# A change to a kernel

A Trainium2 kernel in Tile. Each change is traced through the code before it is run; then its result is given, and at the end why.

## The inputs

From the reference program:

~~~python
kernel_name = 'mk_adj_preln_d2_adj_256_2c36fb'
~~~

The reference program's inputs, by name, type and shape:

~~~text
x: float32 [16, 1024, 256]
adj: int32 [16, 1024, 1024]
L0_gnn_gamma1: float32 [256]
L0_gnn_beta1: float32 [256]
L0_gnn_gamma2: float32 [256]
L0_gnn_beta2: float32 [256]
L0_gnn_W1: float32 [256, 1024]
L0_gnn_b1: float32 [1024]
L0_gnn_W2: float32 [1024, 256]
L0_gnn_b2: float32 [256]
L1_gnn_W: float32 [256, 256]
L1_gnn_a_1: float32 [256, 1]
L1_gnn_a_2: float32 [256, 1]
L1_gnn_a_12: float32 [256, 256]
L1_gnn_W_1: float32 [256, 256]
L1_gnn_W_2: float32 [256, 256]
~~~

## The kernel

This version passes the check below. Parts that the changes do not touch are left out, as marked.

~~~python
import math
from contextlib import ExitStack
import concourse.bass as bass
import concourse.tile as tile
from concourse import mybir
from concourse.masks import make_identity
from concourse._compat import with_exitstack
F32 = mybir.dt.float32
BF16 = mybir.dt.bfloat16
FP8 = mybir.dt.float8e5
I32 = mybir.dt.int32
AF = mybir.ActivationFunctionType
ALU = mybir.AluOpType
P = 128
# ... lines 15 to 20 stand in the diff
    ctx: ExitStack,
    tc: tile.TileContext,
    x: bass.AP,
    adj: bass.AP,
    gamma1: bass.AP,
    beta1: bass.AP,
    gamma2: bass.AP,
    beta2: bass.AP,
    W1: bass.AP,
    b1: bass.AP,
    W2: bass.AP,
    b2: bass.AP,
    W: bass.AP,
    a_1: bass.AP,
    a_2: bass.AP,
    a_12: bass.AP,
    W_1: bass.AP,
    W_2: bass.AP,
    out: bass.AP,
):
    nc = tc.nc
    B, N, D = x.shape
    DFF = W1.shape[1]
    H, HD = 8, D // 8
    SLOT = 64
    NT = N // P
    NPAIR = H // 2
    DC = D // P
    FC = DFF // P
    QW = 512
    NQH = N // QW
    TPH = QW // P
    SCALE = 1.0 / math.sqrt(HD)
    const = ctx.enter_context(tc.tile_pool(name="const", bufs=1))
    xp = ctx.enter_context(tc.tile_pool(name="xp", bufs=2))
    adjp = ctx.enter_context(tc.tile_pool(name="adjp", bufs=2))
    mqp = ctx.enter_context(tc.tile_pool(name="mqp", bufs=NT + 2))
    mkp = ctx.enter_context(tc.tile_pool(name="mkp", bufs=NT))
    bigp = ctx.enter_context(tc.tile_pool(name="bigp", bufs=3))
    midp = ctx.enter_context(tc.tile_pool(name="midp", bufs=5))
    rowp = ctx.enter_context(tc.tile_pool(name="rowp", bufs=5))
    tmpp = ctx.enter_context(tc.tile_pool(name="tmpp", bufs=2))
    smallp = ctx.enter_context(tc.tile_pool(name="smallp", bufs=3))
    psc = ctx.enter_context(tc.tile_pool(name="psc", bufs=3, space=bass.MemoryType.PSUM))
    psm = ctx.enter_context(tc.tile_pool(name="psm", bufs=2, space=bass.MemoryType.PSUM))
    def sc_tile(name):
        return psc.tile([P, 2, QW], F32, tag="sc", name=name)
    def ps_tile(shape, name, dtype=F32):
        return psm.tile(shape, dtype, tag="ps", name=name)
    def load_x():
        xt = xp.tile([P, NT, D], F32, tag="x", name=f"x_{b}")
# ... lines 72 to 74 left out
        a = adjp.tile([P, N], I32, tag="adj", name=f"adj_{b}_{t}")
        nc.sync.dma_start(a, adj[bass.ds(bi, 1), t * P : (t + 1) * P, :].rearrange("o p k -> p (o k)"))
        m = mqp.tile([P, N], BF16, tag="mq", name=f"mq_{b}_{t}")
        nc.vector.tensor_scalar(m, a, 0.0, NEG, op0=ALU.is_le, op1=ALU.mult)
        return m
    ident = const.tile([P, P], F32, name="ident")
# ... lines 81 to 87 left out
        nc.scalar.dma_start(t, bass.AP(tensor=src.tensor, offset=src.offset, ap=[[0, P], [1, D]]))
# ... lines 89 to 91 left out
        nc.scalar.dma_start(t, bass.AP(tensor=src.tensor, offset=src.offset, ap=[[1, P], [P, n]]))
# ... lines 93 to 104 left out
    a1c = columns(a_1, DC, "a1c")
    a2c = columns(a_2, DC, "a2c")
    w1 = weight(W1, "w1")
    w2 = weight(W2, "w2")
    wl = weight(W, "wl")
    wa = weight(a_12, "wa")
    wo1 = weight(W_1, "wo1")
    wo2 = weight(W_2, "wo2")
    def norm_stats(src, nt, name):
        st = smallp.tile([P, nt, nc.vector.BN_STATS_DIM], F32, tag="st", name=f"st_{name}")
        mv = smallp.tile([P, nt, nc.vector.BN_AGGR_DIM], F32, tag="mv", name=f"mv_{name}")
        for t in range(nt):
            nc.vector.bn_stats(st[:, t, :], src[:, t, :])
            nc.vector.bn_aggr(mv[:, t, :], st[:, t, :])
        ve = smallp.tile([P, nt], F32, tag="ve", name=f"ve_{name}")
        nc.vector.tensor_scalar_add(ve, mv[:, :, 1], EPS)
        rs = smallp.tile([P, nt], F32, tag="rs", name=f"rs_{name}")
        nc.gpsimd.tensor_tensor(rs, ve, mhalf[:, :nt], op=ALU.pow)
        return mv, rs
    def normalize(dst, src, mv, rs, t):
        nc.vector.tensor_scalar(
            dst, src, mv[:, t, 0:1], rs[:, t : t + 1], op0=ALU.subtract, op1=ALU.mult
        )
    b = 0
    with tc.For_i(0, B, 1) as bi:
        xt = load_x()
        mq = [load_mask(t) for t in range(NT)]
        mv, rs = norm_stats(xt, NT, f"a{b}")
        h = midp.tile([P, NT, D], F32, tag="mid", name=f"h_{b}")
# ... lines 134 to 136 left out
        va = bigp.tile([P, NT, H, SLOT], F32, tag="big", name=f"va_{b}")
        nc.gpsimd.memset(va[:, :, :, HD:], 0.0)
        nc.gpsimd.memset(va[:, :, :, HD : HD + 1], 1.0)
        mv, rs = norm_stats(h, NT, f"b{b}")
        kT = bigp.tile([P, NPAIR, N], F32, tag="big", name=f"kT_{b}")
        for t in range(NT):
            nrm = tmpp.tile([P, D], F32, tag="w1", bufs=4, name=f"nrm_{b}_{t}")
# ... lines 144 to 194 left out
        mk = []
        for kt in range(NT):
# ... lines 197 to 199 left out
            m = mkp.tile([P, N], BF16, tag="mk", name=f"mk_{b}_{kt}")
# ... lines 201 to 241 left out
            rl = smallp.tile([P, TPH, 2], F32, tag="rl", name=f"rl_{b}_{pr}_{qh}")
            nc.vector.reciprocal(rl, pt[:, :, :, HD])
            ot = tmpp.tile([P, TPH, 2, HD], F32, tag="w1", bufs=4, name=f"ot_{b}_{pr}_{qh}")
# ... lines 245 to 250 left out
        before = None
# ... lines 252 to 257 left out
        mv, rs = norm_stats(h, NT, f"c{b}")
        for qh in range(NQH):
            y = rowp.tile([P, TPH, D], F32, tag="row", name=f"y_{b}_{qh}")
            yT = midp.tile([P, DC, QW], F32, tag="mid", name=f"yT_{b}_{qh}")
# ... lines 262 to 305 left out
        mv, rs = norm_stats(xt, NT, f"d{b}")
        fT = midp.tile([P, DC, N], F32, tag="mid", name=f"fT_{b}")
        for qh in range(NQH):
# ... lines 309 to 318 left out
        hT = midp.tile([P, DC, N], F32, tag="mid", name=f"hT_{b}")
        tT = midp.tile([P, DC, N], F32, tag="mid", name=f"tT_{b}")
        def project(dst, wt, src, name, bias=None):
            for oc in range(DC):
                pp = sc_tile(f"{name}_{b}_{oc}")
                for dc in range(DC):
                    for qh in range(NQH):
                        nc.tensor.matmul(
                            pp[:, qh, :],
                            wt[:, dc, oc * P : (oc + 1) * P],
                            src[:, dc, qh * QW : (qh + 1) * QW],
                            start=(dc == 0),
                            stop=(dc == DC - 1),
                        )
                pf = pp.rearrange("p c q -> p (c q)")
                if bias is None:
                    nc.scalar.copy(dst[:, oc, :], pf)
                else:
                    nc.vector.tensor_scalar_add(dst[:, oc, :], pf, bias[:, oc : oc + 1])
# ... lines 338 to 351 left out
        gw = midp.tile([P, NT, D], F32, tag="mid", name=f"gw_{b}")
        for t0 in range(0, NT, 2):
            pg = ps_tile([P, 2, D], f"pg_{b}_{t0}")
# ... lines 355 to 364 left out
        def logits(t):
            lp = sc_tile(f"lg_{b}_{t}")
            for dc in range(DC):
                for c in range(NQH):
                    nc.tensor.matmul(
                        lp[:, c, :],
                        tT[:, dc, t * P : (t + 1) * P],
                        hT[:, dc, c * QW : (c + 1) * QW],
                        start=(dc == 0),
                        stop=(dc == DC - 1),
                    )
            e = rowp.tile([P, N], F32, tag="row", name=f"e1_{b}_{t}")
            nc.scalar.activation(
                e, lp.rearrange("p c k -> p (c k)"), AF.Identity, bias=ay[:, t : t + 1]
            )
            m1 = smallp.tile([P, 3], F32, tag="m1", name=f"m1_{b}_{t}")
            nc.vector.tensor_tensor_reduce(
                e, e, mq[t], 1.0, -3.0e38, op0=ALU.add, op1=ALU.max, accum_out=m1[:, 0:1]
            )
            nc.vector.scalar_tensor_tensor(e, e, ALPHA, e, op0=ALU.mult, op1=ALU.max)
            nc.vector.scalar_tensor_tensor(
                m1[:, 1:2], m1[:, 0:1], ALPHA, m1[:, 0:1], op0=ALU.mult, op1=ALU.max
            )
            nc.vector.tensor_scalar_mul(m1[:, 2:3], m1[:, 1:2], -1.0)
            l1 = smallp.tile([P, 2], F32, tag="l1", name=f"l1_{b}_{t}")
            nc.scalar.activation(e, e, AF.Exp, bias=m1[:, 2:3], accum_out=l1[:, 0:1])
            nc.vector.reciprocal(l1[:, 1:2], l1[:, 0:1])
            return e, l1
        def attend(t, e, l1):
# ... lines 394 to 396 left out
            pT = rowp.tile([P, NT, P], F32, tag="row", name=f"pT_{b}_{t}")
# ... lines 398 to 408 left out
            z = tmpp.tile([P, D], F32, tag="w1", bufs=4, name=f"z_{b}_{t}")
            nc.scalar.copy(z, pf)
            pa = ps_tile([P, D], f"pa_{b}_{t}")
# ... lines 412 to 416 left out
            en = tmpp.tile([P, D], F32, tag="w1", bufs=4, name=f"en_{b}_{t}")
# ... lines 418 to 423 left out
        before = None
        for t in range(NT):
            e, l1 = logits(t)
            if before is not None:
                attend(*before)
            before = (t, e, l1)
        attend(*before)
@with_exitstack
def fast_path(
    ctx: ExitStack,
    tc: tile.TileContext,
    x: bass.AP,
    adj: bass.AP,
    gamma1: bass.AP,
    beta1: bass.AP,
    gamma2: bass.AP,
    beta2: bass.AP,
    W1: bass.AP,
    b1: bass.AP,
    W2: bass.AP,
    b2: bass.AP,
    W: bass.AP,
    a_1: bass.AP,
    a_2: bass.AP,
    a_12: bass.AP,
# ... lines 449 to 454 stand in the diff
    DFF = W1.shape[1]
    H, HD = 8, D // 8
    GH = 4
    NG = H // GH
    NT = N // P
    DC = D // P
    FC = DFF // P
    QW = 512
    NQH = N // QW
    TPH = QW // P
    CW = 256
    NCH = N // CW
    TPC = CW // P
    SCALE = 1.0 / math.sqrt(HD)
    pool = lambda name, bufs, **kw: ctx.enter_context(tc.tile_pool(name=name, bufs=bufs, **kw))
    const = pool("const", 1)
# ... lines 471 to 483 stand in the diff
    pso = pool("pso", 1, space=bass.MemoryType.PSUM)
    psm = pool("psm", 3, space=bass.MemoryType.PSUM)
    def ps_tile(shape, name, dtype=F32):
        return psm.tile(shape, dtype, tag="ps", name=name)
    def fetch_mask(b, t, tag):
        halves = []
        for c in range(0, N, QW):
            a = adjp.tile([P, QW], I32, tag=f"adj{tag}", name=f"adj_{tag}_{b}_{t}_{c}")
            nc.sync.dma_start(a, adj[b, t * P : (t + 1) * P, c : c + QW])
            halves.append(a)
        return b, t, tag, halves
    def convert_mask(b, t, tag, halves, absent):
        m = mqp.tile([P, N], BF16, tag=tag, name=f"{tag}_{b}_{t}")
        for i, a in enumerate(halves):
            nc.vector.tensor_scalar(
                m[:, i * QW : (i + 1) * QW], a, 0.0, absent, op0=ALU.is_le, op1=ALU.mult
            )
        return m
    ident = const.tile([P, P], F32, name="ident")
    make_identity(nc, ident)
    identb = const.tile([P, P], BF16, name="identb")
    nc.vector.tensor_copy(identb, ident)
    ones = const.tile([P, HD], F32, name="ones")
# ... lines 507 to 511 left out
    def broadcast_row(src, name):
        t = const.tile([P, D], F32, name=name)
        nc.scalar.dma_start(t, bass.AP(tensor=src.tensor, offset=src.offset, ap=[[0, P], [1, D]]))
        return t
    def columns(src, n, name):
        t = const.tile([P, n], F32, name=name)
        nc.scalar.dma_start(t, bass.AP(tensor=src.tensor, offset=src.offset, ap=[[1, P], [P, n]]))
        return t
    def weight(src, name, pad=0):
        k, n = src.shape
        t = const.tile([P, k // P, n + pad], F32, name=name)
        nc.scalar.dma_start(t[:, :, :n], src.rearrange("(c p) n -> p c n", p=P))
        return t
    g1 = broadcast_row(gamma1, "g1")
    be1 = broadcast_row(beta1, "be1")
# ... lines 527 to 530 left out
    a1c = columns(a_1, DC, "a1c")
    a2c = columns(a_2, DC, "a2c")
    w1 = weight(W1, "w1")
    w2 = weight(W2, "w2")
# ... lines 535 to 541 stand in the diff
        return t
    def transposed(src, name):
        dst = ep.tile([P, DC, D], F32, tag="e", name=name)
        for oc in range(DC):
            pt = ps_tile([P, DC, P], f"p_{name}_{oc}")
            for ic in range(DC):
                nc.tensor.transpose(pt[:, ic, :], src[:, ic, oc * P : (oc + 1) * P], ident)
            nc.vector.tensor_copy(dst[:, oc, :], pt.rearrange("p c q -> p (c q)"))
        return dst
    def product(dst, lhs, rhs, n, name):
        for oc in range(DC):
            pp = ps_tile([P, n], f"p_{name}_{oc}")
            for kc in range(DC):
                nc.tensor.matmul(
                    pp,
                    lhs[:, kc, oc * P : (oc + 1) * P],
                    rhs[:, kc, :n],
                    start=(kc == 0),
                    stop=(kc == DC - 1),
# ... lines 561 to 572 stand in the diff
        st = smallp.tile([P, nt, nc.vector.BN_STATS_DIM], F32, tag="st", name=f"st_{name}")
        mv = smallp.tile([P, nt, nc.vector.BN_AGGR_DIM], F32, tag="mv", name=f"mv_{name}")
        for t in range(nt):
            nc.vector.bn_stats(st[:, t, :], srcs[t])
            nc.vector.bn_aggr(mv[:, t, :], st[:, t, :])
        ve = smallp.tile([P, nt], F32, tag="ve", name=f"ve_{name}")
        nc.vector.tensor_scalar_add(ve, mv[:, :, 1], EPS)
        rs = smallp.tile([P, nt], F32, tag="rs", name=f"rs_{name}")
        nc.gpsimd.tensor_tensor(rs, ve, mhalf[:, :nt], op=ALU.pow)
        return mv, rs
    def normalize(dst, src, mv, rs, t):
        nc.vector.tensor_scalar(
            dst, src, mv[:, t, 0:1], rs[:, t : t + 1], op0=ALU.subtract, op1=ALU.mult
        )
    clock = [0.0]
    deferred = []
    def defer(us, f):
        deferred.append((clock[0] + us, len(deferred), f))
        return clock[0] + us
    def run_deferred(until=0.0):
        while True:
            due = [d for d in deferred if d[0] <= max(until, clock[0])]
            if not due:
                return
            d = min(due, key=lambda d: d[:2])
            deferred.remove(d)
            d[2]()
    hs = {}
    def prologue(b, st):
        h = hs[b] = hp.tile([P, NT, D], F32, tag="h", name=f"h_{b}")
        va = st["va"] = vp.tile([P, NT, D], F32, tag="va", name=f"va_{b}")
        kT = st["kT"] = vp.tile([P, NG, N], F32, tag="kT", name=f"kT_{b}")
        stats = {}
        def load(i):
            ts = slice(i * TPC, (i + 1) * TPC)
            nc.sync.dma_start(
                h[:, ts, :], x[b, i * CW : (i + 1) * CW, :].rearrange("(t p) d -> p t d", p=P)
            )
        def measure(i, which):
            stats[which, i] = norm_stats(
                [h[:, i * TPC + j, :] for j in range(TPC)], f"{which}{b}_{i}"
            )
        def rectify(i):
            mv, rs = stats["a", i]
            nm = smallp.tile([P, TPC], F32, tag="nm", name=f"nm_{b}_{i}")
            nc.vector.scalar_tensor_tensor(
                nm, mv[:, :, 0], -1.0, rs, op0=ALU.mult, op1=ALU.mult
            )
            for j in range(TPC):
                t = i * TPC + j
                nc.scalar.activation(
                    h[:, t, :], h[:, t, :], AF.Relu, bias=nm[:, j : j + 1], scale=rs[:, j : j + 1]
                )
        def value(i):
            mv, rs = stats["b", i]
            for j in range(TPC):
                t = i * TPC + j
                nrm = tmpp.tile([P, D], F32, tag="w1", bufs=4, name=f"nrm_{b}_{t}")
                normalize(nrm, h[:, t, :], mv, rs, j)
# ... lines 632 to 643 stand in the diff
            rectify,
            lambda i: measure(i, "b"),
            value,
            turn,
        ]
        for k in range(NCH + len(steps) - 1):
            for n in reversed(range(len(steps))):
                if 0 <= k - n < NCH:
                    steps[n](k - n)
# ... lines 653 to 662 stand in the diff
            yield
            pt = ps_tile([P, NT, P], f"ptm_{b}_{qh}_{i}", BF16)
            for kt in range(NT):
                nc.tensor.transpose(pt[:, kt, :], mq[:, kt * P : (kt + 1) * P], identb)
            nc.scalar.copy(m[:, :, i * P : (i + 1) * P], pt, saturate=False)
            clock[0] += 0.5
            if i + 1 < TPH:
# ... lines 670 to 676 stand in the diff
            nc.tensor.matmul(
                den[j * HD : (j + 1) * HD, :], ones, acc[j // 2][:, j % 2, :], start=True, stop=True
            )
        ds = tmpp.tile([P, QW], F32, tag="w2", bufs=3, name=f"ds_{b}_{g}_{qh}")
        nc.scalar.copy(ds, den)
        totalled.append((b, qh, g, ds, os))
    def finish(b, qh, g, ds, os):
        h = hs[b]
        pts = []
        for n, c in (("ds", ds), ("os", os)):
            pt = ps_tile([P, TPH, P], f"pt{n}_{b}_{g}_{qh}")
            for t in range(TPH):
                nc.tensor.transpose(pt[:, t, :], c[:, t * P : (t + 1) * P], ident)
            pts.append(pt.rearrange("p t (j d) -> p t j d", d=HD))
        rl = smallp.tile([P, TPH, GH], F32, tag="rl", name=f"rl_{b}_{g}_{qh}")
        nc.vector.reciprocal(rl, pts[0][:, :, :, 0])
        ot = tmpp.tile([P, TPH, GH, HD], F32, tag="w2", bufs=3, name=f"ot_{b}_{g}_{qh}")
        nc.vector.tensor_mul(ot, pts[1], rl.unsqueeze(3).to_broadcast([P, TPH, GH, HD]))
        ho = h[:, qh * TPH : (qh + 1) * TPH, g * P : (g + 1) * P]
        nc.gpsimd.tensor_add(ho, ho, ot.rearrange("p t j d -> p t (j d)"))
    def attention(b, st):
        va, kT = st["va"], st["kT"]
        def scores(qh, g, kt):
            qs = slice(qh * QW, (qh + 1) * QW)
            sc = psc.tile([P, GH, QW], F32, tag="sc", name=f"s_{b}_{g}_{qh}_{kt}")
            for j in range(GH):
                r = slice(j * HD, (j + 1) * HD)
                nc.tensor.matmul(
                    sc[:, j, :],
                    kT[r, g, kt * P : (kt + 1) * P],
                    kT[r, g, qs],
                    start=True,
                    stop=True,
                )
# ... lines 711 to 717 stand in the diff
            return es
        acc = {}
        def weigh(qh, g, kt, es):
            if kt == 0:
                acc[g, qh] = pso.tile([P, QW], F32, tag="o", name=f"o_{b}_{g}_{qh}")
            o = acc[g, qh]
            for j in range(GH):
                nc.tensor.matmul(
                    o[j * HD : (j + 1) * HD, :],
                    va[:, kt, (g * GH + j) * HD : (g * GH + j + 1) * HD],
                    es[j // 2][:, j % 2, :],
# ... lines 729 to 731 left out
            if kt == NT - 1:
                c = tmpp.tile([P, QW], F32, tag="w2", bufs=3, name=f"os_{b}_{g}_{qh}")
                nc.vector.tensor_copy(c, o)
# ... lines 735 to 772 stand in the diff
            xt.append(xbp.tile([P, D], F32, tag="xb", name=f"xb_{b}_{t}"))
            nc.sync.dma_start(xt[t], x[b, t * P : (t + 1) * P, :])
# ... lines 775 to 798 stand in the diff
                    yT[:, dc, :],
                    pt[:, dc, :],
                    g2[:, dc : dc + 1],
                    be2[:, dc : dc + 1],
                    op0=ALU.mult,
                    op1=ALU.add,
                )
            return yT
        def expand(c, yT):
            hid = midp.tile([P, FC, CW], F32, tag="mid", name=f"hid_{b}_{c}")
            for f0 in range(0, FC, 2):
                ph = ps_tile([P, 2, CW], f"ph_{b}_{c}_{f0}")
                for i in range(2):
                    for dc in range(DC):
                        nc.tensor.matmul(
                            ph[:, i, :],
                            w1[:, dc, (f0 + i) * P : (f0 + i + 1) * P],
# ... lines 816 to 827 left out
        def contract(c, hid):
            hid, ready = hid
            run_deferred(ready)
            for i in range(TPC):
                t = c * TPC + i
                po = ps_tile([P, D], f"po_{b}_{t}")
# ... lines 834 to 841 left out
                nc.vector.tensor_add(xt[t], po, xt[t])
                yield 3.5, True
        ft, ready1 = {}, {}
        def prepare1(c):
            mv, rs = norm_stats(xt[c * TPC : (c + 1) * TPC], f"d{b}_{c}")
            def apply():
# ... lines 848 to 854 stand in the diff
            for i in range(TPC):
                for dc in range(DC):
                    nc.tensor.transpose(
# ... lines 858 to 865 stand in the diff
                    wm[:, dc, oc * P : (oc + 1) * P],
                    fT[:, dc, qh * QW : (qh + 1) * QW],
                    start=(dc == 0),
# ... lines 869 to 877 stand in the diff
                    pg,
                    fT[:, dc, t * P : (t + 1) * P],
                    wo2[:, dc, :],
# ... lines 881 to 926 stand in the diff
            for dc in range(DC):
                nc.tensor.matmul(
                    pf,
                    fT[:, dc, t * P : (t + 1) * P],
                    wo1[:, dc, :],
                    start=(dc == 0),
                    stop=(dc == DC - 1),
# ... lines 934 to 972 stand in the diff
        yield 0.5, True
        prepare1(0)
        yield from contract(1, hid[1])
        hid[3] = yield from expand(3, yT[3])
        prepare1(1)
        yield from contract(2, hid[2])
        fT = midp.tile([P, DC, N], F32, tag="mid", name=f"fT_{b}")
        turn1(0, fT)
        yield 0.5, True
        prepare1(2)
        po = contract(3, hid[3])
        yield next(po)
# ... lines 985 to 1038 stand in the diff
            yield start + (end - start) * (i + 1) / n
    states = [{} for _ in range(B + 1)]
# ... lines 1041 to 1054 stand in the diff
                except StopIteration as end:
                    tail = end.value
# ... lines 1057 to 1078 stand in the diff
        places[i] = next(streams[i], None)
# ... lines 1080 to 1085 stand in the diff
            tc.add_manual_dep(
                i,
                last[i.engine],
                mybir.DependencyInfo(mybir.DependencyClass.NoSync, mybir.DependencyReason.DATA),
                reason="order",
            )
        last[i.engine] = i.name
BOUND = 72.0
# ... lines 1094 to 1121 stand in the diff
    "L1_gnn_W", "L1_gnn_a_1", "L1_gnn_a_2", "L1_gnn_a_12", "L1_gnn_W_1", "L1_gnn_W_2",
]
def kernel(**inputs):
    import numpy as _np
    import concourse.bacc as _bacc
    import concourse.tile as _tile
    from concourse import mybir as _mybir
    from concourse.bass_utils import run_bass_kernel_spmd as _run
    nc = _bacc.Bacc("TRN2", target_bir_lowering=False, num_devices=1)
    arrays, args = {}, []
    for name in _INS:
        a = _np.ascontiguousarray(inputs[name])
        arrays[f"in_{name}_dram"] = a
        args.append(nc.dram_tensor(f"in_{name}_dram", a.shape, _mybir.dt.from_np(a.dtype), kind="ExternalInput").ap())
    shape = inputs["x"].shape
    args.append(nc.dram_tensor("out_0_dram", shape, _mybir.dt.float32, kind="ExternalOutput").ap())
    with _tile.TileContext(nc) as tc:
        kernel_body(tc, *args)
    r = _run(nc, [arrays], core_ids=[0])
    return r.results[0]["out_0_dram"]
~~~

## The check

Each version is built for the chip and then run in the instruction-level simulator with its race detector on. The run must end, and the outputs must be finite and agree with the reference within bounds. A version can fail by a data race, a semaphore race, a deadlock, NaN or inf, wrong values, a read of memory that it has not written, or a refusal by the build. The simulator fills memory that was never written with NaN and refuses most reads of bytes that still belong to an earlier tile. Tile gives a tile its slot at its first write; tiles of one tag take their slots in the order in which the code first writes them, while other ready work may be reordered; a deadlock over slots is found when the kernel is built. The race detector takes semaphore waits and drains, with what follows from them, as order. Queue order serves between TensorE's matmuls and transposes, except in the row-tile case below; on another engine it does not order a compute instruction's write after an earlier compute instruction's read, whatever the distance. It also counts as data races, when nothing orders them, two engines on one PSUM bank and 32-partition quadrant, reads included; two matmuls from different row tiles of one tiling mode into one bank and quadrant; and two Pool instructions in which different Q7 cores both read or both write the same 16 partitions, the cores being counted from each operand's start partition. A wait on an engine's compute instruction covers its earlier compute instructions. Most reads of SBUF or PSUM bytes last written under another tensor's name are refused, padding included.

## Change 1, to the kernel above

~~~diff
--- before.py
+++ after.py
@@ -15,6 +15,9 @@
 EPS = 1e-5
 NEG = -(2.0**53)
 NEG8 = -57344.0
+SHIFT = 32.0
+DEN_MIN = 1.0e-24
+DEN_MAX = 1.0e36
 ALPHA = 0.2
 @with_exitstack
 def general_path(
@@ -449,6 +452,7 @@
     W_1: bass.AP,
     W_2: bass.AP,
     out: bass.AP,
+    redo: bass.AP,
 ):
     nc = tc.nc
     B, N, D = x.shape
@@ -471,13 +475,13 @@
     xbp = pool("xbp", NT + 2)
     adjp = pool("adjp", 2)
     mqp = pool("mqp", 2)
-    mkp = pool("mkp", 2)
+    mkp = pool("mkp", 4)
     hp = pool("hp", 2)
     vp = pool("vp", 2)
     midp = pool("midp", 3)
-    ep = pool("ep", 4)
+    ep = pool("ep", 5)
     accp = pool("accp", 2)
-    lp1 = pool("lp1", 2)
+    lp1 = pool("lp1", 6)
     tmpp = pool("tmpp", 2)
     smallp = pool("smallp", 3)
     psc = pool("psc", 1, space=bass.MemoryType.PSUM)
@@ -535,7 +539,12 @@
     wo1 = weight(W_1, "wo1")
     wo2 = weight(W_2, "wo2", pad=2)
     wm = const.tile([P, DC, D], F32, name="wm")
-    w_a1 = const.tile([P, DC], F32, name="w_a1")
+    w_a2 = const.tile([P, DC], F32, name="w_a2")
+    shift = const.tile([P, 1], F32, name="shift")
+    nc.gpsimd.memset(shift, -SHIFT)
+    gw = const.tile([P, NT, D + 2], F32, name="gw")
+    nc.gpsimd.memset(gw[:, :, D + 1 : D + 2], 1.0)
+    dens = const.tile([P, B * NT], F32, name="dens")
     def staged(src, name):
         t = ep.tile([P, DC, D], F32, tag="e", name=name)
         nc.scalar.dma_start(t, src.rearrange("(c p) n -> p c n", p=P))
@@ -561,12 +570,11 @@
                 )
             nc.vector.tensor_copy(dst[:, oc, :], pp)
     wT = transposed(staged(W, "wl"), "wT")
-    waT = transposed(staged(a_12, "wa"), "waT")
     wb = ep.tile([P, DC, D], F32, tag="e", name="wb")
-    product(wb, waT, wT, D, "wb")
+    product(wb, staged(a_12, "wa"), wT, D, "wb")
     product(wm, wT, wb, D, "wm")
-    product(w_a1.unsqueeze(2), wT, a1c.unsqueeze(2), 1, "w_a1")
-    product(wo2[:, :, D : D + 1], wT, a2c.unsqueeze(2), 1, "w_a2")
+    product(w_a2.unsqueeze(2), wT, a2c.unsqueeze(2), 1, "w_a2")
+    product(wo2[:, :, D : D + 1], wT, a1c.unsqueeze(2), 1, "w_a1")
     nc.gpsimd.memset(wo2[:, :, D + 1 : D + 2], 0.0)
     def norm_stats(srcs, name):
         nt = len(srcs)
@@ -632,12 +640,13 @@
                 nc.gpsimd.tensor_mul(nrm, nrm, g1)
                 nc.gpsimd.tensor_add(va[:, t, :], nrm, be1)
         def turn(i):
-            for j in range(TPC):
-                t = i * TPC + j
-                pt = ps_tile([P, NG, P], f"ptk_{b}_{t}")
-                for g in range(NG):
-                    nc.tensor.transpose(pt[:, g, :], va[:, t, g * P : (g + 1) * P], ident)
-                nc.scalar.copy(kT[:, :, t * P : (t + 1) * P], pt)
+            pt = ps_tile([P, NG, CW], f"ptk_{b}_{i}")
+            for g in range(NG):
+                for j in range(TPC):
+                    nc.tensor.transpose(
+                        pt[:, g, j * P : (j + 1) * P], va[:, i * TPC + j, g * P : (g + 1) * P], ident
+                    )
+            nc.scalar.copy(kT[:, :, i * CW : (i + 1) * CW], pt)
         steps = [
             load,
             lambda i: measure(i, "a"),
@@ -653,10 +662,10 @@
             clock[0] += 0.9 * (k >= 5)
             yield
     def turn_masks(b, qh, st):
-        m = st[qh] = mkp.tile([P, NT, QW], FP8, tag="mk", name=f"mk_{b}_{qh}")
         ts = list(range(qh * TPH, (qh + 1) * TPH))
         raw = fetch_mask(b, ts[0], "a")
         yield
+        m = st[qh] = mkp.tile([P, NT, QW], FP8, tag="mk", name=f"mk_{b}_{qh}")
         mq = convert_mask(*raw, NEG8)
         raw = fetch_mask(b, ts[1], "a")
         for i in range(TPH):
@@ -670,7 +679,7 @@
                 mq = convert_mask(*raw, NEG8)
             if i + 2 < TPH:
                 raw = fetch_mask(b, ts[i + 2], "a")
-    scored, weighed, totalled = [], [], []
+    scored, weighed, summed, totalled = [], [], [], []
     def total(b, qh, g, os, acc):
         den = ps_tile([P, QW], f"den_{b}_{g}_{qh}")
         for j in range(GH):
@@ -711,7 +720,10 @@
             mb = st[qh][:, kt, :].unsqueeze(1).to_broadcast([P, 2, QW])
             es = []
             for i in range(2):
-                e = ep.tile([P, 2, QW], F32, tag="e", name=f"e_{b}_{g}_{qh}_{kt}_{i}")
+                if kt == 0:
+                    e = accp.tile([P, 2, QW], F32, tag=f"acc{i}", name=f"acc_{b}_{g}_{qh}_{i}")
+                else:
+                    e = ep.tile([P, 2, QW], F32, tag="e", name=f"e_{b}_{g}_{qh}_{kt}_{i}")
                 nc.vector.tensor_tensor(e, sc[:, 2 * i : 2 * i + 2, :], mb, op=ALU.add)
                 nc.scalar.activation(e, e, AF.Exp, scale=SCALE)
                 es.append(e)
@@ -735,38 +747,47 @@
                 weighed.append((b, qh, g, c, sums[g, qh]))
         sums = {}
         def add_up(qh, g, kt, es):
-            if kt == 0:
-                sums[g, qh] = [
-                    accp.tile([P, 2, QW], F32, tag=f"acc{i}", name=f"acc_{b}_{g}_{qh}_{i}")
-                    for i in range(2)
-                ]
             for e, a in zip(es, sums[g, qh]):
-                nc.gpsimd.dma_start(a, e, accum_op=ALU.bypass if kt == 0 else ALU.add)
+                nc.gpsimd.dma_start(a, e, accum_op=ALU.add)
         units = [(qh, g, kt) for qh in range(NQH) for g in range(NG) for kt in range(NT)]
         for u in units:
             es = scores(*u)
             go_on()
-            ready = defer(4.0, lambda u=u, es=es: add_up(*u, es))
-            scored.append((ready, weigh, (*u, es)))
+            qh, g, kt = u
+            if kt == 0:
+                sums[g, qh] = es
+            else:
+                defer(3.0, lambda u=u, es=es: add_up(*u, es))
+            scored.append((weigh, (*u, es)))
             yield
     def go_on():
-        was_weighed, was_totalled = weighed[:], totalled[:]
-        weighed.clear()
-        totalled.clear()
+        was_weighed, was_summed, was_totalled = weighed[:], summed[:], totalled[:]
+        for l in (weighed, summed, totalled):
+            l.clear()
         if scored:
-            ready, f, args = scored.pop()
-            run_deferred(ready)
+            f, args = scored.pop()
             f(*args)
-        for args in was_weighed:
+        summed.extend(was_weighed)
+        for args in was_summed:
             total(*args)
         for args in was_totalled:
             finish(*args)
         clock[0] += 2.0
     def close_attention():
-        for _ in range(3):
+        for _ in range(4):
             go_on()
             yield
-    def rest(b, tail):
+    def prepare(b, st, c):
+        h = hs[b]
+        ts = range(c * TPC, (c + 1) * TPC)
+        mv, rs = norm_stats([h[:, t, :] for t in ts], f"c{b}_{c}")
+        def apply():
+            y = tmpp.tile([P, TPC, D], F32, tag="y", name=f"y_{b}_{c}")
+            for i, t in enumerate(ts):
+                normalize(y[:, i, :], h[:, t, :], mv, rs, i)
+            st["y", c] = y, None
+        st["y", c] = None, defer(3.0, apply)
+    def rest(b, st, tail):
         h = hs[b]
         xt = []
         for t in range(NT):
@@ -775,24 +796,18 @@
         def add_residuals(t):
             nc.gpsimd.tensor_add(h[:, t, :], h[:, t, :], b2r)
             nc.gpsimd.tensor_add(xt[t], xt[t], h[:, t, :])
-        y, ready = {}, {}
-        def prepare(c):
-            ts = range(c * TPC, (c + 1) * TPC)
-            mv, rs = norm_stats([h[:, t, :] for t in ts], f"c{b}_{c}")
-            def apply():
-                y[c] = tmpp.tile([P, TPC, D], F32, tag="y", name=f"y_{b}_{c}")
-                for i, t in enumerate(ts):
-                    normalize(y[c][:, i, :], h[:, t, :], mv, rs, i)
-                    defer(4.0 * i + 2.0, lambda t=t: add_residuals(t))
-            ready[c] = defer(3.0, apply)
         def turn(c):
-            run_deferred(ready[c])
+            if st["y", c][1] is not None:
+                run_deferred(st["y", c][1])
+            y = st["y", c][0]
+            for i in range(TPC):
+                defer(4.0 * i + 2.0, lambda t=c * TPC + i: add_residuals(t))
             yT = tmpp.tile([P, DC, CW], F32, tag="yT", name=f"yT_{b}_{c}")
             pt = ps_tile([P, DC, CW], f"pty_{b}_{c}")
             for dc in range(DC):
                 for i in range(TPC):
                     nc.tensor.transpose(
-                        pt[:, dc, i * P : (i + 1) * P], y[c][:, i, dc * P : (dc + 1) * P], ident
+                        pt[:, dc, i * P : (i + 1) * P], y[:, i, dc * P : (dc + 1) * P], ident
                     )
             for dc in range(DC):
                 nc.vector.tensor_scalar(
@@ -848,7 +863,7 @@
                 ft[c] = tmpp.tile([P, TPC, D], F32, tag="y", name=f"ft_{b}_{c}")
                 for i in range(TPC):
                     normalize(ft[c][:, i, :], xt[c * TPC + i], mv, rs, i)
-            ready1[c] = defer(3.0, apply)
+            ready1[c] = defer(5.0, apply)
         def turn1(c, fT):
             run_deferred(ready1[c])
             pt = ps_tile([P, DC, CW], f"ptf_{b}_{c}")
@@ -858,8 +873,8 @@
                         pt[:, dc, i * P : (i + 1) * P], ft[c][:, i, dc * P : (dc + 1) * P], ident
                     )
             nc.scalar.activation(fT[:, :, c * CW : (c + 1) * CW], pt, AF.Relu)
-        def project(qh, oc, fT, tT):
-            pp = ps_tile([P, QW], f"ptT_{b}_{oc}_{qh}")
+        def project(qh, oc, fT, uT):
+            pp = ps_tile([P, QW], f"puT_{b}_{oc}_{qh}")
             for dc in range(DC):
                 nc.tensor.matmul(
                     pp,
@@ -869,9 +884,9 @@
                     stop=(dc == DC - 1),
                 )
             nc.scalar.activation(
-                tT[:, oc, qh * QW : (qh + 1) * QW], pp, AF.Identity, bias=w_a1[:, oc : oc + 1]
-            )
-        def values(t, fT, gw):
+                uT[:, oc, qh * QW : (qh + 1) * QW], pp, AF.Identity, bias=w_a2[:, oc : oc + 1]
+            )
+        def values(t, fT):
             pg = ps_tile([P, D + 2], f"pg_{b}_{t}")
             for dc in range(DC):
                 nc.tensor.matmul(
@@ -881,46 +896,29 @@
                     start=(dc == 0),
                     stop=(dc == DC - 1),
                 )
-            (nc.vector.tensor_copy if t % 2 else nc.scalar.copy)(gw[:, t, :], pg)
-        def logits(t, c, e):
-            lg = ps_tile([P, QW], f"lg_{b}_{t}_{c}")
-            for dc in range(DC):
-                nc.tensor.matmul(
-                    lg,
-                    tT[:, dc, t * P : (t + 1) * P],
-                    fT[:, dc, c * QW : (c + 1) * QW],
-                    start=(dc == 0),
-                    stop=(dc == DC - 1),
-                )
-            nc.scalar.activation(
-                e[:, c * QW : (c + 1) * QW], lg, AF.Identity, bias=gw[:, t, D : D + 1]
-            )
-        def soften(t, e, mq):
-            m1 = smallp.tile([P, 3], F32, tag="m1", name=f"m1_{b}_{t}")
-            l1 = smallp.tile([P, 2], F32, tag="l1", name=f"l1_{b}_{t}")
-            def mask():
-                nc.vector.tensor_tensor_reduce(
-                    e, e, mq, 1.0, -3.0e38, op0=ALU.add, op1=ALU.max, accum_out=m1[:, 0:1]
-                )
-                nc.vector.scalar_tensor_tensor(e, e, ALPHA, e, op0=ALU.mult, op1=ALU.max)
+            (nc.vector.tensor_copy if t % 2 else nc.scalar.copy)(gw[:, t, : D + 1], pg[:, : D + 1])
+        def weights(c, i):
+            lg = ps_tile([P, 2, CW], f"lg_{b}_{c}_{i}")
+            for j in range(2):
+                for dc in range(DC):
+                    nc.tensor.matmul(
+                        lg[:, j, :],
+                        uT[:, dc, (2 * i + j) * P : (2 * i + j + 1) * P],
+                        fT[:, dc, c * CW : (c + 1) * CW],
+                        start=(dc == 0),
+                        stop=(dc == DC - 1),
+                    )
+            e = lp1.tile([P, 2, CW], F32, tag="e1", name=f"e1_{b}_{c}_{i}")
+            qs = slice(c % 2 * CW, (c % 2 + 1) * CW)
+            for j in range(2):
+                kt = 2 * i + j
                 nc.vector.scalar_tensor_tensor(
-                    m1[:, 1:2], m1[:, 0:1], ALPHA, m1[:, 0:1], op0=ALU.mult, op1=ALU.max
-                )
-                nc.vector.tensor_scalar_mul(m1[:, 2:3], m1[:, 1:2], -1.0)
-            def exponentiate():
-                nc.scalar.activation(e, e, AF.Exp, bias=m1[:, 2:3], accum_out=l1[:, 0:1])
-            defer(1.0, mask)
-            defer(4.5, exponentiate)
-            ready = defer(6.5, lambda: nc.vector.reciprocal(l1[:, 1:2], l1[:, 0:1]))
-            return l1, ready
-        def turn_weights(t, e, half):
-            pt = ps_tile([P, TPH, P], f"ptp_{b}_{t}_{half}")
-            for i in range(TPH):
-                k = half * TPH + i
-                nc.tensor.transpose(pt[:, i, :], e[:, k * P : (k + 1) * P], ident)
-            pT = lp1.tile([P, TPH, P], F32, tag="pT", bufs=3, name=f"pT_{b}_{t}_{half}")
-            nc.scalar.copy(pT, pt)
-            return pT
+                    e[:, j, :], lg[:, j, :], gw[:, kt, D : D + 1], st[c // 2][:, kt, qs],
+                    op0=ALU.add, op1=ALU.add,
+                )
+            nc.vector.scalar_tensor_tensor(e, e, ALPHA, e, op0=ALU.mult, op1=ALU.max)
+            ready = defer(2.5, lambda: nc.scalar.activation(e, e, AF.Exp, bias=shift))
+            return e, ready
         def own(t):
             z = tmpp.tile([P, D], F32, tag="w1", bufs=4, name=f"z_{b}_{t}")
             pf = ps_tile([P, D], f"pf_{b}_{t}")
@@ -934,39 +932,41 @@
                 )
             nc.scalar.activation(z, pf, AF.Identity, bias=minus1)
             return z
-        def attend(t, pTs, l1, z):
-            pa = ps_tile([P, D], f"pa_{b}_{t}")
+        def attend(t, es):
+            run_deferred(max(ready for _, ready in es))
+            z = own(t)
+            pa = ps_tile([P, D + 2], f"pa_{b}_{t}")
             for kt in range(NT):
                 nc.tensor.matmul(
                     pa,
-                    pTs[kt // TPH][:, kt % TPH, :],
-                    gw[:, kt, :D],
+                    es[kt // 2][0][:, kt % 2, t % TPC * P : (t % TPC + 1) * P],
+                    gw[:, kt, :],
                     start=(kt == 0),
                     stop=(kt == NT - 1),
                 )
-            nc.vector.scalar_tensor_tensor(z, pa, l1[:, 1:2], z, op0=ALU.mult, op1=ALU.add)
+            n = b * NT + t
+            rl = smallp.tile([P, 1], F32, tag="l1", name=f"l1_{b}_{t}")
+            nc.vector.tensor_copy(dens[:, n : n + 1], pa[:, D + 1 : D + 2])
+            nc.vector.reciprocal(rl, dens[:, n : n + 1])
+            nc.vector.scalar_tensor_tensor(z, pa[:, :D], rl, z, op0=ALU.mult, op1=ALU.add)
             en = tmpp.tile([P, D], F32, tag="w1", bufs=4, name=f"en_{b}_{t}")
             def store():
                 nc.vector.scalar_tensor_tensor(en, en, 1.0, xt[t], op0=ALU.min, op1=ALU.add)
                 nc.vector.scalar_tensor_tensor(z, z, -1.0, en, op0=ALU.max, op1=ALU.add)
                 nc.sync.dma_start(out[b, t * P : (t + 1) * P, :], z)
             defer(1.0, lambda: nc.scalar.activation(en, z, AF.Exp, bias=ones[:, 0:1]))
-            defer(3.0, store)
-        prepare(0)
-        yield 0.0, True
-        prepare(1)
-        yield 0.0, True
+            defer(6.0, store)
         yT = {0: turn(0)}
         yield 0.5, True
         hid = {0: (yield from expand(0, yT[0]))}
         yT[1] = turn(1)
         yield 0.5, True
         yield from tail()
-        prepare(2)
+        prepare(b, st, 2)
         hid[1] = yield from expand(1, yT[1])
         yT[2] = turn(2)
         yield 0.5, True
-        prepare(3)
+        prepare(b, st, 3)
         yield from contract(0, hid[0])
         hid[2] = yield from expand(2, yT[2])
         yT[3] = turn(3)
@@ -985,54 +985,37 @@
         turn1(1, fT)
         yield 0.5, True
         yield from po
-        tT = midp.tile([P, DC, N], F32, tag="mid", name=f"tT_{b}")
-        gw = midp.tile([P, NT, D + 2], F32, tag="gw", bufs=1, name=f"gw_{b}")
+        uT = midp.tile([P, DC, N], F32, tag="mid", name=f"uT_{b}")
         prepare1(3)
-        raw = fetch_mask(b, 0, "b")
+        t = 0
         for qh in range(NQH):
             for oc in range(DC):
-                project(qh, oc, fT, tT)
+                project(qh, oc, fT, uT)
                 yield 1.75, True
-                if (qh, oc) == (0, 1):
-                    turn1(2, fT)
+                if qh == 0:
+                    turn1(2 + oc, fT)
                     yield 0.5, True
-                for i in range(2):
-                    values(qh * TPH + oc * 2 + i, fT, gw)
-                    yield 0.9, i == 1
-                if (qh, oc) == (0, 1):
-                    turn1(3, fT)
-                    yield 0.5, True
-        mq = convert_mask(*raw, NEG)
-        raw = fetch_mask(b, 1, "b")
-        def weights(t, e, l1):
-            run_deferred(l1[1])
-            z = own(t)
-            return [turn_weights(t, e, i) for i in range(2)], z
+                for _ in range(2):
+                    values(t, fT)
+                    t += 1
+                    yield 0.9, t % 2 == 0
         before = None
-        for t in range(NT):
-            e = lp1.tile([P, N], F32, tag="e1", name=f"e1_{b}_{t}")
-            for c in range(NQH):
-                logits(t, c, e)
-                yield 1.75, c == 0
-            l1 = soften(t, e, mq)
-            if before is not None:
-                pTs, z = weights(*before)
+        for c in range(NCH):
+            es = []
+            for i in range(NT // 2):
+                es.append(weights(c, i))
                 yield 1.75, True
-            if t + 1 < NT:
-                mq = convert_mask(*raw, NEG)
-            if t + 2 < NT:
-                raw = fetch_mask(b, t + 2, "b")
-            if before is not None:
-                attend(before[0], pTs, before[2][0], z)
-                yield 3.5, False
-            before = (t, e, l1)
+                if before is not None and i == 1:
+                    for t in range(TPC):
+                        attend((c - 1) * TPC + t, before)
+                        yield 4.3, True
+            before = es
         def tail():
-            pTs, z = weights(*before)
-            yield 1.75, True
-            attend(before[0], pTs, before[2][0], z)
-            yield 3.5, True
+            for i in range(TPC):
+                attend((NCH - 1) * TPC + i, before)
+                yield 4.3, True
         return tail
-    B_US = 151.0
+    B_US = 138.0
     def spread(pieces, n, start, end):
         yield start
         for i, _ in enumerate(pieces):
@@ -1041,14 +1024,14 @@
     def stream_a():
         for b in range(B):
             yield from spread(attention(b, states[b]), 32, b, b + 1)
-        yield from spread(close_attention(), 3, B, B + 0.05)
+        yield from spread(close_attention(), 4, B, B + 0.05)
     def stream_b():
-        tail = lambda: iter([(5.3, True)])
+        tail = lambda: iter([(8.6, True)])
         for b in range(B):
             done = 0.0
-            place = b + 0.93
+            place = b + 0.98
             yield place
-            pieces = rest(b, tail)
+            pieces = rest(b, states[b], tail)
             while True:
                 try:
                     us, others = next(pieces)
@@ -1057,22 +1040,25 @@
                     break
                 clock[0] += us
                 done += us
-                if done == 0.0:
-                    place += 0.03
-                elif others:
+                if others:
                     place = b + 1 + done / B_US
                 yield place
         for us, _ in tail():
             clock[0] += us
             yield B + 1
+    def stream_p():
+        for b in range(B):
+            for c in range(2):
+                yield b + 0.85 + 0.05 * c
+                prepare(b, states[b], c)
     def stream_c():
         for b in range(B):
             yield from spread(prologue(b, states[b]), 9, b - 0.6, b - 0.05)
     def stream_m():
         for b in range(B):
             for qh in range(NQH):
-                yield from spread(turn_masks(b, qh, states[b]), 5, b + 0.5 * qh - 0.44, b + 0.5 * qh - 0.03)
-    streams = [stream_a(), stream_b(), stream_c(), stream_m()]
+                yield from spread(turn_masks(b, qh, states[b]), 5, b + 0.5 * qh - 0.23, b + 0.5 * qh - 0.03)
+    streams = [stream_a(), stream_b(), stream_p(), stream_c(), stream_m()]
     places = [next(s, None) for s in streams]
     while any(p is not None for p in places):
         i = min((p, i) for i, p in enumerate(places) if p is not None)[1]
@@ -1080,6 +1066,23 @@
         run_deferred()
     clock[0] += 100.0
     run_deferred()
+    good = ep.tile([P, B * NT], F32, tag="e", name="good")
+    nc.vector.tensor_scalar(good, dens, DEN_MIN, None, op0=ALU.is_ge)
+    nc.vector.scalar_tensor_tensor(good, dens, DEN_MAX, good, op0=ALU.is_le, op1=ALU.mult)
+    seen = smallp.tile([P, 2], F32, tag="seen", name="seen")
+    nc.vector.tensor_reduce(seen[:, 0:1], good, axis=mybir.AxisListType.X, op=ALU.add)
+    sq = ep.tile([P, DC * D + 2 * DC], F32, tag="e", name="sq")
+    for src, o, n in ((wm, 0, DC * D), (w_a2, DC * D, DC), (wo2[:, :, D], DC * D + DC, DC)):
+        src = src.rearrange("p c n -> p (c n)") if len(src.shape) == 3 else src
+        nc.vector.tensor_tensor(sq[:, o : o + n], src, src, op=ALU.mult)
+    nc.vector.tensor_reduce(seen[:, 1:2], sq, axis=mybir.AxisListType.X, op=ALU.add)
+    pn = ps_tile([1, 2], "pn")
+    nc.tensor.matmul(pn, ones[:, 0:1], seen, start=True, stop=True)
+    fit = smallp.tile([1, 2], F32, tag="fit", name="fit")
+    nc.vector.tensor_scalar(fit[:, 0:1], pn[:, 0:1], float(P * B * NT), None, op0=ALU.is_ge)
+    nc.vector.tensor_scalar(fit[:, 1:2], pn[:, 1:2], 1.0e4, None, op0=ALU.is_le)
+    nc.vector.tensor_mul(fit[:, 0:1], fit[:, 0:1], fit[:, 1:2])
+    nc.vector.tensor_scalar(redo, fit[:, 0:1], -1.0, 1.0, op0=ALU.mult, op1=ALU.add)
     last = {}
     for i in nc.cur_bb.bb.instructions:
         if i.engine in last:
@@ -1094,28 +1097,32 @@
 def kernel_body(tc, x, adj, gamma1, beta1, *rest):
     nc = tc.nc
     D = x.shape[2]
-    with tc.tile_pool(name="bound", bufs=1) as pool:
-        r = pool.tile([1, 2, D], F32, name="bound_rows")
-        for i, src in enumerate((gamma1, beta1)):
-            nc.sync.dma_start(
-                r[:, i, :], bass.AP(tensor=src.tensor, offset=src.offset, ap=[[0, 1], [1, D]])
-            )
-        m = pool.tile([1, 2], F32, name="bound_max")
-        nc.vector.tensor_reduce(
-            m, r, axis=mybir.AxisListType.X, op=ALU.max, apply_absolute_value=True
-        )
-        s = pool.tile([1, 1], F32, name="bound_sum")
-        nc.vector.tensor_scalar_mul(s, m[:, 1:2], math.sqrt(32.0))
-        nc.vector.scalar_tensor_tensor(s, m[:, 0:1], 16.0, s, op0=ALU.mult, op1=ALU.add)
-        flag = pool.tile([1, 1], I32, name="bounded")
-        nc.vector.tensor_scalar(
-            flag, s, math.sqrt(BOUND * math.sqrt(32.0)), None, op0=ALU.is_le
-        )
+    with tc.tile_pool(name="flags", bufs=1) as flags:
+        flag = flags.tile([1, 1], I32, name="bounded")
+        redo = flags.tile([1, 1], I32, name="redo")
+        with tc.tile_pool(name="bound", bufs=1) as pool:
+            r = pool.tile([1, 2, D], F32, name="bound_rows")
+            for i, src in enumerate((gamma1, beta1)):
+                nc.sync.dma_start(
+                    r[:, i, :], bass.AP(tensor=src.tensor, offset=src.offset, ap=[[0, 1], [1, D]])
+                )
+            m = pool.tile([1, 2], F32, name="bound_max")
+            nc.vector.tensor_reduce(
+                m, r, axis=mybir.AxisListType.X, op=ALU.max, apply_absolute_value=True
+            )
+            s = pool.tile([1, 1], F32, name="bound_sum")
+            nc.vector.tensor_scalar_mul(s, m[:, 1:2], math.sqrt(32.0))
+            nc.vector.scalar_tensor_tensor(s, m[:, 0:1], 16.0, s, op0=ALU.mult, op1=ALU.add)
+            nc.vector.tensor_scalar(
+                flag, s, math.sqrt(BOUND * math.sqrt(32.0)), None, op0=ALU.is_le
+            )
+        nc.vector.tensor_scalar(redo, flag, -1.0, 1.0, op0=ALU.mult, op1=ALU.add)
         bounded = nc.values_load(flag[0:1, 0:1], min_val=0, max_val=1)
-    with tc.If(bounded > 0) as cond:
-        fast_path(tc, x, adj, gamma1, beta1, *rest)
-    with cond.Else():
-        general_path(tc, x, adj, gamma1, beta1, *rest)
+        with tc.If(bounded > 0):
+            fast_path(tc, x, adj, gamma1, beta1, *rest, redo)
+        again = nc.values_load(redo[0:1, 0:1], min_val=0, max_val=1)
+        with tc.If(again > 0):
+            general_path(tc, x, adj, gamma1, beta1, *rest)
 _INS = [
     "x", "adj", "L0_gnn_gamma1", "L0_gnn_beta1", "L0_gnn_gamma2", "L0_gnn_beta2",
     "L0_gnn_W1", "L0_gnn_b1", "L0_gnn_W2", "L0_gnn_b2",
~~~

### Trace

1. The hunks in order.
- Constants `SHIFT`, `DEN_MIN`, `DEN_MAX`; argument `redo`.
- Pools: `mkp` 2→4, `ep` 4→5, `lp1` 2→6.
- `const` tiles `w_a2`, `shift`, `gw` [P,NT,D+2], `dens`; memsets on GpSimd.
- Set-up products: `waT` dropped, `a1c`/`a2c` swapped.
- Prologue `turn`: one PSUM tile [P,NG,CW].
- `turn_masks`: the `mk` tile call moves past a yield.
- `scores`: at kt 0, `e` is the `acc{i}` tile; `add_up` always accumulates; `defer(3.0)`; `run_deferred(ready)` leaves `go_on`; new stage `summed`.
- `prepare` moves out, with `stream_p`; `add_residuals` is deferred from `turn`.
- `project`, `values`, `weights`, `attend` are rewritten for transposed logits, `lp1` tag `e1`, and `pa` [P,D+2].
- Stream timings; the final `good`/`sq`/`pn`/`fit`/`redo` block; two `If` blocks in `kernel_body`.

2. Sizes. `32` units = NQH·NG·NT, chunks 0..3 and `HD = 32` give D=256, N=1024, NT=8, NG=2, NQH=2, TPC=2, DC=2. `ptk` is 2·256·4 = 2048 B, `lg` 2048 B, `pa` 258·4 = 1032 B. Each fits one bank of tag `ps`. The two `lg` groups run one after the other (j outer, dc inner), so the second `start` clears bits only after group 0 is complete.

3. SBUF growth per partition: `mk` +2×4096, `e` +4096, `e1` 6×2048 against 2×4096 (+4096), `pT` −3×2048, tag `b` masks −2×2048 −2×2048. `gw` only moves pools. These come to +2 KiB net; the total cannot be formed.

4. Does the accumulating DMA spoil `weigh` at kt 0? `acc` is now both the kt 0 exponentials, read by `es[j // 2][:, j % 2, :]` in `weigh(kt=0)`, and the destination of `nc.gpsimd.dma_start(a, e, accum_op=ALU.add)`. Unit kt 0: `scores`, `go_on`, `sums[g, qh] = es`, append `weigh`. Unit kt 1: `scores`, `go_on` pops and traces `weigh(kt=0)`, then `defer(3.0, add_up)`. The matmul reads are traced before the first DMA write, so Tile sees a write after read and places the wait. The DMAs on one `acc` are read-modify-writes of one tile and get chained the same way. The bytes were written first by `tensor_tensor(e, ...)` under the name `acc_...`.

5. Is the kt 7 add traced before `total`? Call the clock c at its `defer`; it is due at c+3. Next unit: `weigh(kt=7)` appends to `weighed`, clock c+2. Second unit: `summed.extend(was_weighed)`, clock c+4, and the main loop's `run_deferred()` traces the add. Third unit: `total`. Fourth: `finish`. `close_attention` has four turns, which match these four steps.

6. Slots under the forced order of `add_manual_dep`. Tag `e`, 5 slots: unit u writes two tiles. Its tiles are read by `weigh` in unit u+1 and by the add, traced by the end of u+2 at the latest (clock +2 per unit). Steady run: allocation order A0 A1 (u), B0 B1 (u+1), C0 (u+2) fill five slots, and C1 needs A0. A0's DMA may be traced after C1's vector write. It sits on the GpSimd queue, so a cycle needs an earlier GpSimd instruction that waits on a later vector instruction. GpSimd work traced after C1's write and before the add can come only from the `go_on` of that unit (`finish`) or from a deferred item due earlier in the same `run_deferred`.

7. `finish` timing. `finish` for a group runs in the `go_on` of unit kt 3 of the next group (kt 0 weigh, kt 1 summed, kt 2 total, kt 3 finish). Units kt 1, 2, 3 allocate the `e` tiles A, B, C; kt 0 used `acc`. The tiles of kt 7 are long released. So in unit kt 3, `scores` traces `tensor_tensor` into C0, then C1, the sixth tile, which needs A0's slot. A's add was deferred in unit kt 1 at c+3. Unit kt 2 brings the clock to c+2, not due unless another stream advances the clock. Unit kt 3: `scores`, then `go_on` traces `weigh`, then `finish`, with vector `reciprocal(rl, ...)`, `tensor_mul(ot, ...)` and `nc.gpsimd.tensor_add(ho, ho, ot...)`. Only afterwards does the clock reach c+4 and the add of A get traced.

8. The cycle. Vector: write of C1 waits for a free `e` slot. The five holders are A0, A1, B0, B1, C0, and each is released only after its GpSimd DMA. GpSimd: add of A stands behind `tensor_add(ho, ho, ot)` by the `reason="order"` edge. That waits on `tensor_mul(ot, ...)`, which stands behind the write of C1 on vector by the same edges. The removed `run_deferred(ready)` used to trace each add in the next unit, before `finish`.

9. Does another stream add 1.0 to the clock between unit kt 1 and unit kt 3? For b≥1 `stream_b` adds at least 0.5 to 4.3 per piece, about 138 over 32 units, so the add is usually due early. For b=0 it is idle until 0.98. Unit n runs at place n/32, and the windows are n = 9..11, 17..19, 25..27, that is 0.281–0.344, 0.531–0.594, 0.781–0.844.
- Masks (0, qh 1): places 0.27, 0.31, 0.35, 0.39, 0.43, 0.47. Pieces run at 0.27 (fetch), 0.31 (convert, fetch, up to the loop's yield), 0.35 (first `clock[0] += 0.5`). Nothing is added in the first window.
- Prologue of b=1 starts at 0.4, outside it too.
So in units 9 to 11 the clock moves by `go_on` alone, and the order of step 7 holds exactly: unit 9 defers after its own +2, unit 10 gives c+2 < c+3, unit 11 traces `finish` for (qh 0, g 0) first.

10. Count check at unit 11. Unit 7's add is traced after unit 9, so those slots return. `e` tiles written: two in 9, two in 10, two in 11, six against `pool("ep", 5)`. The kernel's lines shown contain no other release. `accp` with 2 slots per tag is sound: group 0's `total` at unit 10 precedes group 2's write at unit 16.

11. Remaining places. `gw`: columns :257 come from `values`, column 257 from the memset, all under the name `gw`; all eight `values` precede `weights`. `project(1, ·)` follows `turn1(2)` and `turn1(3)`; `values` 0..3 need chunks 0, 1 only. `e1`: four tiles of chunk c−1 plus two of c make 6 before `attend`. `stream_p` at 0.85 reads `h` tiles 0..3, finished at units 11 and 19. The swap is consistent: `uT` = wm^T f + W a2 per key against f per query, plus f·W a1 per key, with `wb` now a12^T W^T. `weights` has one PSUM tensor input. `dens` is fully written before `good`. Whether an FP8 `in1`, or an I32 `redo` written inside an `If`, is accepted is not settled by the printed lines.

12. Weighing. The slot cycle of steps 8 to 10 is fixed by trace order and the per-engine order edges, so it stands on every schedule, in batch 0 at unit 11, and should be found when the kernel is built, ahead of any numerical matter such as overflow under the fixed `SHIFT`. The doubt is whether the order edges bind the scheduler's slot allocation for DMAs issued from GpSimd; the condition guarding `add_manual_dep` is partly left out. The forecast is a deadlock.

Verdict before the run: it deadlocks (chance of passing: 14 in 100).

### Result

The version deadlocked.

~~~text
DeadlockException: Deadlock detected!
Tile adj_a_0_6_0_699 (needed by I-700, InstDMACopy from kernel.py::496) is waiting for a slot of tag 'adja' of pool 'adjp' (bufs=2); all of that tag's slots are held by adj_a_0_5_0_628, adj_a_0_5_512_630.
Tile e_0_1_0_3_1_662 (needed by I-663, InstTensorTensor from kernel.py::727) is waiting for a slot of tag 'e' of pool 'ep' (bufs=5); all of that tag's slots are held by e_0_1_0_1_0_611, e_0_1_0_1_1_614, e_0_1_0_2_0_637, e_0_1_0_2_1_640, e_0_1_0_3_0_659.
Tile s_0_1_0_4_703 (needed by I-704, InstMatmult from kernel.py::713) is waiting for a slot of tag 'sc' of pool 'psc' (bufs=1); all of that tag's slots are held by s_0_1_0_3_654.
If the tiles on a line above must be live at the same time, raise bufs= for their tag or give some of them another tag.
  line 1145, in kernel: with _tile.TileContext(nc) as tc:
~~~

## Trying a fix

Steps 7 to 10 found it. Tile e_0_1_0_3_1_662 is C1 of unit 11, refused by 5 held slots, A0 to C0; unit 9's add is due too late. The lines on 'adja' and 'sc' likely only follow. The add must be traced before unit 11.

~~~diff
--- before.py
+++ after.py
@@ -758,5 +758,5 @@
                 sums[g, qh] = es
             else:
-                defer(3.0, lambda u=u, es=es: add_up(*u, es))
+                defer(2.0, lambda u=u, es=es: add_up(*u, es))
             scored.append((weigh, (*u, es)))
             yield
~~~

Each go_on adds 2.0, so unit 9's add is due when unit 10 ends, whatever other streams add, and run_deferred traces it before unit 11's scores. The sixth tile then waits only on earlier traced work. No count or space grows. The first run stopped at slots, so a second fault may hide: the FP8 operands, the write of redo inside the If, or another tag such as 'w1' or 'mv'. Passing is likelier than not. Chance of passing: 69 in 100.

The patched version passed the check.

The run confirms that this delay caused the deadlock, and that the `FP8` operand, the write of `redo` inside the `If` and the SBUF total are accepted. Nothing was run on a chip. The patch cures the fault for the check. It gives up 1.0 of the add's delay in the trace clock; the five slots, the merged `acc` tiles and the `summed` stage stay.

## Why change 1 failed

A slot comes back only after the tile's last reader, so under the `reason="order"` edges that reader must be traced before the write that needs the slot, or at least with nothing ahead of it on its queue that waits on that write. Before the change, `run_deferred(ready)` in `go_on` traced each add in the next unit, ahead of `finish`; the change removed that call and left a delay longer than one unit's 2.0.

On a chip. The build stops while the instructions are being ordered, so no program exists and nothing reaches a chip.

The trace in hindsight. The forecast of a deadlock was right, and steps 7 to 10 decided it. One remark in step 12 is false: the guard of `add_manual_dep` is printed whole in the diff, as `if i.engine in last:`. On step 12's doubt, that loop exempts no instruction, and the deadlock fits order edges that bind the GpSimd DMAs, though the message does not print them. The pass of the patched version answers step 11's doubts over the FP8 `in1` and the I32 `redo`, and shows that the space whose total step 3 could not form is enough.

To carry over. Where a kernel forces trace order per engine and a change delays the instruction that last reads a tile, count the tiles of that tag written before the reader is traced, and check whether anything queued ahead of the reader waits on the write that needs the slot.
